# Keeping the last block's up projection in PSUM instead of an SBUF copy, with matching changes to banks, waits and PE filler matmuls

A Trainium2 kernel in raw Bass, reviewed for correctness before it was run.

## The reference

~~~python
import numpy as np
import jax
import jax.numpy as jnp
def _softmax(x, axis=-1):
    return jax.nn.softmax(x, axis=axis)
def _gelu(x):
    return jax.nn.gelu(x, approximate=True)
def _silu(x):
    return jax.nn.silu(x)
def _sigmoid(x):
    return jax.nn.sigmoid(x)
def _layernorm(x, axis=-1, eps=1e-05):
    m = jnp.mean(x, axis=axis, keepdims=True)
    v = jnp.var(x, axis=axis, keepdims=True)
    return (x - m) / jnp.sqrt(v + eps)
def _scatter_add(tgt, idx, src, axis=0):
    return tgt.at[idx].add(src)
def _segment_sum(src, seg, n):
    return jax.ops.segment_sum(src, seg, n)
kernel_name = 'mk_flamingo_gated_d2_seqx_r8_cee5df'
def setup_inputs(seed: int=0):
    np.random.seed(seed)
    _w = jnp.asarray
    def _rec_inputs():
        import jax
        import jax.numpy as jnp
        _rk = jax.random.key(seed)
        x = 7.22e-05 + 1 * jax.random.normal(jax.random.fold_in(_rk, 1), (4, 256, 128), jnp.float32)
        _lenS = 256 - jax.random.randint(jax.random.fold_in(_rk, 7), (4,), 0, max(1, 256 // 4) + 1, jnp.int32)
        _lenS2 = 64 - jax.random.randint(jax.random.fold_in(_rk, 8), (4,), 0, max(1, 64 // 4) + 1, jnp.int32)
        _ctx_1024P = jax.random.normal(jax.random.fold_in(_rk, 11), (4, 16, 128), jnp.float32)
        _ctx_1024c = jax.random.dirichlet(jax.random.fold_in(_rk, 511), 0.3 * jnp.ones((16,), jnp.float32), (4, 64))
        _ctx_1024t = jnp.einsum('bsk,bkd->bsd', _ctx_1024c, _ctx_1024P)
        _ctx_1024t = _ctx_1024t * jax.lax.rsqrt(jnp.mean(jnp.square(_ctx_1024t)) + 1e-12) * 0.953939
        ctx_1024 = 4.13588e-05 + 0.999923 * (_ctx_1024t + 0.3 * jax.random.normal(jax.random.fold_in(_rk, 611), (4, 64, 128), jnp.float32))
        _g = jax.random.normal(jax.random.fold_in(_rk, 9001), (2, 2), jnp.float32)
        _g = jnp.sign(_g) * jnp.maximum(jnp.abs(_g), 1.0) + (_g == 0) * 1.0
        g_xattn = _g[0]
        g_ffn = _g[1]
        return (x, ctx_1024, g_xattn, g_ffn)
    x, ctx_1024, g_xattn, g_ffn = _rec_inputs()
    def _L0_xattn_setup():
        import jax, jax.numpy as jnp
        import numpy as np
        B, SQ, SK, D = (4, 256, 256, 128)
        key = jax.random.key(seed)
        ks = jax.random.split(key, 8)
        s = 1.0 / np.sqrt(D)
        return {'input_seq': jax.random.normal(ks[0], (B, SQ, D), jnp.float32), 'condition_seq': jax.random.normal(ks[1], (B, SK, D), jnp.float32), 'Wq': jax.random.normal(ks[2], (D, D), jnp.float32) * s, 'bq': jnp.zeros((D,), jnp.float32), 'Wk': jax.random.normal(ks[3], (D, D), jnp.float32) * s, 'bk': jnp.zeros((D,), jnp.float32), 'Wv': jax.random.normal(ks[4], (D, D), jnp.float32) * s, 'bv': jnp.zeros((D,), jnp.float32)}
    _L0_xattn_all = _L0_xattn_setup()
    _L0_xattn_in = {k: v for k, v in _L0_xattn_all.items() if k in ('Wq', 'bq', 'Wk', 'bk', 'Wv', 'bv')}
    del _L0_xattn_all
    def _L0_ffn_setup():
        import jax, jax.numpy as jnp
        import numpy as np
        B, S, H, E, K = (4, 256, 128, 8, 2)
        key = jax.random.key(seed)
        k0, k1, k2, k3 = jax.random.split(key, 4)
        x = jax.random.normal(k0, (B, S, H), dtype=jnp.float32)
        router_w = jax.random.normal(k1, (E, H), dtype=jnp.float32) * np.float32(1.0 / np.sqrt(H))
        xav1 = np.float32(np.sqrt(2.0 / (2 * H + H)))
        w1 = jax.random.normal(k2, (E, 2 * H, H), dtype=jnp.float32) * xav1
        w2 = jax.random.normal(k3, (E, H, 2 * H), dtype=jnp.float32) * xav1
        return {'x': x, 'router_w': router_w, 'w1': w1, 'w2': w2}
    _L0_ffn_all = _L0_ffn_setup()
    _L0_ffn_in = {k: v for k, v in _L0_ffn_all.items() if k in ('router_w', 'w1', 'w2')}
    del _L0_ffn_all
    def _L1_xattn_setup():
        import jax, jax.numpy as jnp
        import numpy as np
        B, T, C, H = (4, 512, 128, 16)
        D = C // H
        def _heads(t):
            b, n, c = t.shape
            return t.reshape(b, n, H, D).transpose(0, 2, 1, 3)
        key = jax.random.key(seed)
        ks = jax.random.split(key, 10)
        s = 1.0 / np.sqrt(C)
        return {'x': jax.random.normal(ks[0], (B, T, C), jnp.float32), 'y': jax.random.normal(ks[1], (B, T, C), jnp.float32), 'Wq': jax.random.normal(ks[2], (C, C), jnp.float32) * s, 'bq': jnp.zeros((C,), jnp.float32), 'Wk': jax.random.normal(ks[3], (C, C), jnp.float32) * s, 'bk': jnp.zeros((C,), jnp.float32), 'Wv': jax.random.normal(ks[4], (C, C), jnp.float32) * s, 'bv': jnp.zeros((C,), jnp.float32), 'Wp': jax.random.normal(ks[5], (C, C), jnp.float32) * s, 'bp': jnp.zeros((C,), jnp.float32)}
    _L1_xattn_all = _L1_xattn_setup()
    _L1_xattn_in = {k: v for k, v in _L1_xattn_all.items() if k in ('Wq', 'bq', 'Wk', 'bk', 'Wv', 'bv', 'Wp', 'bp')}
    del _L1_xattn_all
    def _L1_ffn_setup():
        import jax, jax.numpy as jnp
        import numpy as np
        BLOCK = 32
        W_BITS = 4
        ACT_BITS = 16
        def act_qdq(x):
            qmax = 2.0 ** (ACT_BITS - 1) - 1.0
            scale = jnp.maximum(jnp.max(jnp.abs(x)) / qmax, 1e-12)
            return jnp.clip(jnp.round(x / scale), -qmax - 1.0, qmax) * scale
        def fixed_qdq_u16(x):
            scale = 1.0 / 65536.0
            return jnp.clip(jnp.round(x / scale), 0.0, 65535.0) * scale
        def lpbq_dequant(w):
            O, I = w.shape
            qmax = 2.0 ** (W_BITS - 1) - 1.0
            wb = w.reshape(O, I // BLOCK, BLOCK)
            s = jnp.maximum(jnp.max(jnp.abs(wb), axis=-1, keepdims=True) / qmax, 1e-12)
            wq = jnp.clip(jnp.round(wb / s), -qmax - 1.0, qmax) * s
            return wq.reshape(O, I)
        key = jax.random.key(seed)
        k1, k2, k3, k4 = jax.random.split(key, 4)
        B, S, H, I = (2, 512, 128, 384)
        x = jax.random.normal(k1, (B, S, H), jnp.float32)
        w_gate = jax.random.normal(k2, (I, H), jnp.float32) * 0.02
        w_up = jax.random.normal(k3, (I, H), jnp.float32) * 0.02
        w_down = jax.random.normal(k4, (H, I), jnp.float32) * 0.02
        return {'x': x, 'w_gate': w_gate, 'w_up': w_up, 'w_down': w_down}
    _L1_ffn_all = _L1_ffn_setup()
    _L1_ffn_in = {k: v for k, v in _L1_ffn_all.items() if k in ('w_gate', 'w_up', 'w_down')}
    del _L1_ffn_all
    return {'x': x, 'ctx_1024': ctx_1024, 'g_xattn': g_xattn, 'g_ffn': g_ffn, 'L0_xattn_Wq': _L0_xattn_in['Wq'], 'L0_xattn_bq': _L0_xattn_in['bq'], 'L0_xattn_Wk': _L0_xattn_in['Wk'], 'L0_xattn_bk': _L0_xattn_in['bk'], 'L0_xattn_Wv': _L0_xattn_in['Wv'], 'L0_xattn_bv': _L0_xattn_in['bv'], 'L0_ffn_router_w': _L0_ffn_in['router_w'], 'L0_ffn_w1': _L0_ffn_in['w1'], 'L0_ffn_w2': _L0_ffn_in['w2'], 'L1_xattn_Wq': _L1_xattn_in['Wq'], 'L1_xattn_bq': _L1_xattn_in['bq'], 'L1_xattn_Wk': _L1_xattn_in['Wk'], 'L1_xattn_bk': _L1_xattn_in['bk'], 'L1_xattn_Wv': _L1_xattn_in['Wv'], 'L1_xattn_bv': _L1_xattn_in['bv'], 'L1_xattn_Wp': _L1_xattn_in['Wp'], 'L1_xattn_bp': _L1_xattn_in['bp'], 'L1_ffn_w_gate': _L1_ffn_in['w_gate'], 'L1_ffn_w_up': _L1_ffn_in['w_up'], 'L1_ffn_w_down': _L1_ffn_in['w_down']}
def reference(x, ctx_1024, g_xattn, g_ffn, L0_xattn_Wq, L0_xattn_bq, L0_xattn_Wk, L0_xattn_bk, L0_xattn_Wv, L0_xattn_bv, L0_ffn_router_w, L0_ffn_w1, L0_ffn_w2, L1_xattn_Wq, L1_xattn_bq, L1_xattn_Wk, L1_xattn_bk, L1_xattn_Wv, L1_xattn_bv, L1_xattn_Wp, L1_xattn_bp, L1_ffn_w_gate, L1_ffn_w_up, L1_ffn_w_down):
    import jax
    import jax.numpy as jnp
    def _L0_xattn_ref(input_seq, condition_seq, Wq, bq, Wk, bk, Wv, bv):
        import jax, jax.numpy as jnp
        import numpy as np
        B, SQ, SK, D = (4, 256, 256, 128)
        q = jnp.einsum('bsd,ed->bse', input_seq, Wq) + bq
        k = jnp.einsum('btd,ed->bte', condition_seq, Wk) + bk
        v = jnp.einsum('btd,ed->bte', condition_seq, Wv) + bv
        scores = jnp.einsum('bse,bte->bst', q, k)
        attn = jax.nn.softmax(scores, axis=-1)
        attended = jnp.einsum('bst,bte->bse', attn, v)
        return attended
    def _L0_ffn_ref(x, router_w, w1, w2):
        import jax, jax.numpy as jnp
        import numpy as np
        B, S, H, E, K = (4, 256, 128, 8, 2)
        bsz, seq, hidden = x.shape
        n_experts = w1.shape[0]
        tokens = x.reshape(-1, hidden)
        T = tokens.shape[0]
        logits = tokens @ router_w.T
        topv, topi = jax.lax.top_k(logits, K)
        w = jax.nn.softmax(topv, axis=-1).astype(tokens.dtype)
        gate = jnp.zeros((T, n_experts), tokens.dtype).at[jnp.arange(T)[:, None], topi].add(w)
        out = jnp.zeros_like(tokens)
        for e in range(n_experts):
            h = jax.nn.gelu(tokens @ w1[e].T, approximate=False)
            y = h @ w2[e].T
            out = out + gate[:, e:e + 1] * y
        return out.reshape(bsz, seq, hidden)
    def _L1_xattn_ref(x, y, Wq, bq, Wk, bk, Wv, bv, Wp, bp):
        import jax, jax.numpy as jnp
        import numpy as np
        B, T, C, H = (4, 512, 128, 16)
        D = C // H
        def _heads(t):
            b, n, c = t.shape
            return t.reshape(b, n, H, D).transpose(0, 2, 1, 3)
        q = jax.nn.softmax(_heads(x @ Wq.T + bq), axis=-1)
        k = jax.nn.softmax(_heads(y @ Wk.T + bk), axis=-1)
        v = _heads(y @ Wv.T + bv)
        k_cumsum = jnp.sum(k, axis=-2, keepdims=True)
        D_inv = 1.0 / jnp.sum(q * k_cumsum, axis=-1, keepdims=True)
        kv = jnp.einsum('bhnd,bhne->bhde', k, v)
        out = q + jnp.einsum('bhnd,bhde->bhne', q, kv) * D_inv
        out = out.transpose(0, 2, 1, 3).reshape(x.shape[0], x.shape[1], C)
        return out @ Wp.T + bp
    def _L1_ffn_ref(x, w_gate, w_up, w_down):
        import jax, jax.numpy as jnp
        import numpy as np
        BLOCK = 32
        W_BITS = 4
        ACT_BITS = 16
        def act_qdq(x):
            qmax = 2.0 ** (ACT_BITS - 1) - 1.0
            scale = jnp.maximum(jnp.max(jnp.abs(x)) / qmax, 1e-12)
            return jnp.clip(jnp.round(x / scale), -qmax - 1.0, qmax) * scale
        def fixed_qdq_u16(x):
            scale = 1.0 / 65536.0
            return jnp.clip(jnp.round(x / scale), 0.0, 65535.0) * scale
        def lpbq_dequant(w):
            O, I = w.shape
            qmax = 2.0 ** (W_BITS - 1) - 1.0
            wb = w.reshape(O, I // BLOCK, BLOCK)
            s = jnp.maximum(jnp.max(jnp.abs(wb), axis=-1, keepdims=True) / qmax, 1e-12)
            wq = jnp.clip(jnp.round(wb / s), -qmax - 1.0, qmax) * s
            return wq.reshape(O, I)
        x = act_qdq(x)
        up = act_qdq(x @ lpbq_dequant(w_up).T)
        gate = act_qdq(x @ lpbq_dequant(w_gate).T)
        sig = fixed_qdq_u16(jax.nn.sigmoid(gate))
        gate = act_qdq(gate * sig)
        o = act_qdq(gate * up)
        return o @ lpbq_dequant(w_down).T
    x = x + jnp.tanh(g_xattn[0]) * _L0_xattn_ref(_layernorm(x, axis=-1), ctx_1024, L0_xattn_Wq, L0_xattn_bq, L0_xattn_Wk, L0_xattn_bk, L0_xattn_Wv, L0_xattn_bv)
    x = x + jnp.tanh(g_ffn[0]) * _L0_ffn_ref(_layernorm(x, axis=-1), L0_ffn_router_w, L0_ffn_w1, L0_ffn_w2)
    x = x + jnp.tanh(g_xattn[1]) * _L1_xattn_ref(_layernorm(x, axis=-1), ctx_1024, L1_xattn_Wq, L1_xattn_bq, L1_xattn_Wk, L1_xattn_bk, L1_xattn_Wv, L1_xattn_bv, L1_xattn_Wp, L1_xattn_bp)
    x = x + jnp.tanh(g_ffn[1]) * _L1_ffn_ref(_layernorm(x, axis=-1), L1_ffn_w_gate, L1_ffn_w_up, L1_ffn_w_down)
    return x
_drawn_inputs = setup_inputs
def setup_inputs(seed=0):
    import zlib
    import numpy as np
    out = dict(_drawn_inputs(seed))
    spreads = {'g_ffn': (-1.0, 0.6),
     'L0_xattn_bq': (0.0, 0.1),
     'L0_xattn_bk': (0.0, 0.8),
     'L0_xattn_bv': (0.0, 0.1),
     'L1_xattn_bq': (0.0, 0.8),
     'L1_xattn_bk': (0.0, 0.8),
     'L1_xattn_bv': (0.0, 0.1),
     'L1_xattn_bp': (0.0, 0.1)}
    factors = {'L1_ffn_w_gate': 8.0, 'L1_ffn_w_up': 8.0, 'L1_ffn_w_down': 8.0}
    for name, (base, spread) in spreads.items():
        noise = np.random.default_rng([zlib.crc32(name.encode()), seed]).standard_normal(out[name].shape)
        drawn = base * np.exp(spread * noise) if base else spread * noise
        out[name] = jnp.asarray(drawn.astype(out[name].dtype))
    for name, factor in factors.items():
        out[name] = (out[name] * factor).astype(out[name].dtype)
    return out
~~~

## The kernel before

This version passed the check below.

Parts that the change does not touch are left out, as marked.

~~~python
import numpy as np
D = 128
BATCH, SEQ, CTX = 4, 256, 64
TOKENS = BATCH * SEQ
HALVES = 2
HT = TOKENS // HALVES
TILES = HT // D
BPH = BATCH // HALVES
TPB = SEQ // D
EXPERTS = 8
FC = 2
HEADS, HD = 16, 8
INTER = 384
IC = INTER // D
QBLOCK = 32
NBLK = D // QBLOCK
LN_EPS = 1e-5
QMAX = 32767.0
WQMAX = 7.0
QMIN_SCALE = 1e-12
SIG_STEPS = 65536.0
ROUND = 1.5 * 2.0 ** 23
PA = {"wq": 0, "wkT": 128, "wvT": 256, "ctxT": 384, "rwT": 640, "bq": 648, "bk": 649}
PA_COLS = 650
PB = {"wqT": 0, "wkT": 128, "wvT": 256, "wpT": 384}
PB_COLS = 512
ROW = {"bv0": 0, "bq1": 128, "bk1": 256, "bv1": 384, "bp1": 512, "g": 640}
ROW_COLS = 644
G_XATTN0, G_XATTN1, G_FFN0, G_FFN1 = 0, 1, 2, 3
def build(nc, x, packa, packb, rows, experts, lpbq, gates, out):
# ... lines 31 to 35 left out
    ACT = mybir.ActivationFunctionType
    ALU = mybir.AluOpType
    X = mybir.AxisListType.X
    ctx = ExitStack()
    with ctx:
        def sb(name, shape, dt=f32):
            return ctx.enter_context(nc.sbuf_tensor(name, shape, dt))
        def sem(name):
            return ctx.enter_context(nc.semaphore(name))
        bank = [ctx.enter_context(nc.psum_tensor(f"bank{i}", [128, 512], f32)) for i in range(8)]
# ... lines 46 to 76 left out
        NUM, DEN = D, 2 * HEADS
# ... lines 78 to 84 left out
        xn = sb("xn", [128, 8, D])
        xT = sb("xT", [128, TOKENS])
        xhi = sb("xhi", [128, TOKENS], f32r)
        xlo = sb("xlo", [128, TOKENS], f32r)
        smax = sb("smax", [128, HALVES, TILES])
        ssum = sb("ssum", [128, HALVES, TILES])
# ... lines 91 to 95 left out
        NT = HALVES * TILES
# ... lines 97 to 105 left out
        ex_ = sb("ex", [128, HALVES, TILES])
        gateT = sb("gateT", [EXPERTS, TOKENS])
        NB = 4
        high_parts = sb("high_parts", [128, 6 * 512], f32r)
# ... lines 110 to 118 left out
        qe, qn, qmax, inv, qeT, ao, aoT = [], [], [], [], [], [], []
        q_exp, q_soft = sb("q_exp", [128, TOKENS]), sb("q_soft", [128, TOKENS])
        gate_rows = (q_exp, q_soft)
        for h in range(HALVES):
            qe.append(q_exp[:, h * HT:(h + 1) * HT])
            qn.append(q_soft[:, h * HT:(h + 1) * HT])
            qmax.append(sb(f"qmax{h}", [128, TILES * HEADS]))
            inv.append(sb(f"inv{h}", [128, TILES, 2, HEADS]))
            qeT.append(hidden[:, h * 512:(h + 1) * 512])
            ao.append(hidden[:, (2 + h) * 512:(3 + h) * 512])
            aoT.append(hidden[:, (4 + h) * 512:(5 + h) * 512])
        x4 = sb("x4", [128, 8, D])
        x4T = sb("x4T", [128, TOKENS])
        wb_max = sb("wb_max", [128, 3 * IC * NBLK])
        wb_s = sb("wb_s", [128, 3 * IC * NBLK])
        wb_r = sb("wb_r", [128, 3 * IC * NBLK])
        wb_i = sb("wb_i", [128, 3 * IC, D])
        wb_d = wb_i
        wT = sb("wT", [128, 3 * IC, D])
        wT_hi = sb("wT_hi", [128, 3 * IC, D], f32r)
        wT_lo = sb("wT_lo", [128, 3 * IC, D], f32r)
        nx = sb("nx", [128, TOKENS], i16)
        gq = sb("gq", [128, IC, TOKENS])
        up = sb("up", [128, IC, TOKENS])
        ng = sb("ng", [128, IC, TOKENS], i16)
        def third(t, dt=None):
            t = t if dt is None else t.bitcast(dt)
            return t.rearrange("p (c n) -> p c n", c=IC)
        nu = third(wexp[:, 0:1536], i16)
        sq = third(wexp[:, 1536:3072], u16)
        sg = third(hidden[:, 0:3072])
        pg = sg
        n3 = ng
        og = gq
        n4 = nu
        o_hi = third(high_parts[:, :])
        o_lo = third(low_parts[:, :])
        res = hidden[:, 3072:4096]
        STG = ("x", "g", "u", "p", "o")
        amax = {k: sb(f"amax_{k}", [128, 6]) for k in STG}
        amax1 = {k: sb(f"amax1_{k}", [128, 1]) for k in STG}
        gmax = {k: sb(f"gmax_{k}", [128, 1]) for k in STG}
        scale = {k: sb(f"scale_{k}", [128, 1]) for k in STG}
        step_raw = {k: sb(f"step_raw_{k}", [128, 1]) for k in STG}
        mul = {k: sb(f"mul_{k}", [128, 1]) for k in STG}
        unit = {k: sb(f"unit_{k}", [128, 1]) for k in "po"}
        per_unit = {k: sb(f"per_unit_{k}", [128, 1]) for k in "po"}
        unit["g"] = unit["u"] = scale["x"]
        per_unit["g"] = per_unit["u"] = mul["x"]
        per_scale = {k: sb(f"per_scale_{k}", [128, 1]) for k in "gup"}
        floor = {k: sb(f"floor_{k}", [128, 1]) for k in "gpo"}
# ... lines 170 to 205 left out
        pg_ready, og_ready, n3_ready = map(sem, ("pg_ready", "og_ready", "n3_ready"))
        nx_ready, xq_ready, gu_mm, gu_ready, gu_free = map(sem, ("nx_ready", "xq_ready", "gu_mm", "gu_ready", "gu_free"))
        ng_ready, sg_ready, sq_ready, nu_ready, n4_ready, ohi_ready, olo_ready = map(
            sem, ("ng_ready", "sg_ready", "sq_ready", "nu_ready", "n4_ready", "ohi_ready", "olo_ready"))
        dn_mm, res_ready, nx_high, ohi_dve, scale_ready = map(
            sem, ("dn_mm", "res_ready", "nx_high", "ohi_dve", "scale_ready"))
        CREDIT = 8
        def nd_bank(h, k):
            return bank[6 + h] if k == 0 else bank[h]
        def half(t, h):
            return t[:, h * HT:(h + 1) * HT]
# ... lines 217 to 244 left out
        def _(pool):
            steps = [0]
            def step(ins):
                steps[0] += 1
                ins.then_inc(pool_step, 1)
                return steps[0]
            def link(ins):
                pool.wait_ge(pool_step, step(ins))
            def rstd_of(n):
                pool.wait_ge(var_ready, n)
# ... lines 255 to 341 left out
        def _(act):
            act.sem_inc(gelu_done, CREDIT)
            act.sem_inc(hi_done, CREDIT)
            def evac(dst, src, ready, n, done):
                act.wait_ge(ready, n)
                act.activation(dst, src, ACT.Copy).then_inc(done, 1)
            def normalise(src, n):
                h = (n - 1) % HALVES
# ... lines 350 to 362 left out
            act.wait_ge(wqk_mm, 1)
            act.activation(wqk[:, :], bank[5][:, 0:256], ACT.Copy).then_inc(wqk_ready, 1)
            evac(half(xT, 0), bank[6][:, :], xT_mm, 1, xT_ready)
            normalise(xin, 2)
# ... lines 367 to 374 left out
            act.wait_ge(kv1_mm, 1)
            act.activation(k1[:, :, :].rearrange("p b d -> p (b d)"), bank[2][:, 0:256], ACT.Copy)
            act.activation(v1[:, :, 0:D], bank[2][:, 256:512].rearrange("p (h d) -> p h d", d=D), ACT.Copy)\
                .then_inc(k1_ready, 1)
            for h in range(HALVES):
                normalise(x2, 3 + h)
                evac(half(xhi, h), bank[h][:, :], xT_mm, 3 + h, xhi_ready)
            act.wait_ge(k1_soft, 1)
            act.activation(k1e[:, :, :], k1[:, :, :], ACT.Exp).then_inc(k1_soft, 1)
# ... lines 384 to 386 left out
            act.wait_ge(gateT_mm, 1)
            act.activation(half(gateT, 0), bank[2][0:EXPERTS, :], ACT.Copy).then_inc(gateT_ready[0], 1)
            def gelu(u, j):
                act.wait_ge(z_ready, CREDIT + u + 1)
                act.wait_ge(gated, CREDIT + u - NB + 1)
                act.activation(ge[j % NB][:, :], bank[4 + j % NB][:, :], ACT.Gelu).then_inc(gelu_done, 1)
            def high(u, j):
                act.wait_ge(gated, CREDIT + u + 1)
                act.wait_ge(y_done, CREDIT + u - NB + 1)
                act.activation(h_hi[j % NB][:, :], hm[j % NB][:, :], ACT.Copy).then_inc(hi_done, 1)
            def units(i, last):
                for j in range(8):
# ... lines 399 to 402 left out
            act.wait_ge(first_rows_mm, 1)
            act.activation(half(gate_rows[0], 0), bank[2][:, :], ACT.Copy).then_inc(rows_in[0], 8)
            with act.Fori(0, EXPERTS // 2 - 1) as i:
                units(i, False)
            units(EXPERTS // 2 - 1, True)
            evac(half(yT, 0), bank[0][:, :], y_done, CREDIT + 30, yT_ready)
            act.activation(warm[:, 1:2], row[0:1, 0:1], ACT.Exp)
            evac(half(yT, 1), bank[1][:, :], y_done, CREDIT + 32, yT_ready)
            for c in range(IC):
                act.wait_ge(wT_mm, c + 1)
                src = bank[2 + c % 2][:, 0:IC * D].rearrange("p (c d) -> p c d", d=D)
                k = slice(IC * c, IC * c + IC)
                act.activation(wT_hi[:, k, :], src, ACT.Copy)
                act.activation(wT[:, k, :], src, ACT.Copy).then_inc(wT_ready, 1)
            for h in range(HALVES):
                normalise(x3, 5 + h)
                evac(half(xT, h), bank[6 + h][:, :], xT_mm, 5 + h, xT_ready)
            for h in range(HALVES):
                act.wait_ge(q_sub, h + 1)
                act.activation(qe[h][:, :], qe[h][:, :], ACT.Exp).then_inc(qe_ready, 1)
                evac(qeT[h], bank[4 + h][:, :], qeT_mm, h + 1, qeT_ready)
            for h in range(HALVES):
                evac(aoT[h], bank[4 + h][:, :], aoT_mm, h + 1, aoT_ready)
            act.activation(warm[:, 0:1], row[0:1, 0:1], ACT.Sigmoid)
            for h in range(HALVES):
                normalise(x4, 7 + h)
            for h in range(HALVES):
                evac(half(x4T, h), bank[4 + h][:, :], x4T_mm, h + 1, x4T_ready)
            act.wait_ge(mul_ready["x"], 1)
            for h in range(HALVES):
                act.wait_ge(xT_mm, 7 + h)
                act.activation(half(nx, h), bank[6 + h][:, :], ACT.Copy, scale=mul["x"][:, :]).then_inc(xq_ready, 1)
            def product(n):
                c, h = n // HALVES, n % HALVES
                dst = gq if c < IC else up
                act.wait_ge(gu_mm, n + 1)
                act.activation(half(dst[:, c % IC, :], h), bank[n % 6][:, :], ACT.Copy).then_inc(gu_ready, 1)
            for n in range(IC * HALVES + 3):
                product(n)
            act.wait_ge(mul_ready["g"], 1)
            for c in range(IC):
                act.activation(ng[:, c, :], gq[:, c, :], ACT.Copy, scale=mul["g"][:, :]).then_inc(ng_ready, 1)
                act.wait_ge(ng_ready, c + 1)
                act.wait_ge(scale_ready, 1)
                act.activation(sg[:, c, :], ng[:, c, :], ACT.Sigmoid, scale=scale["g"][:, :])\
                    .then_inc(sg_ready, 1)
                for k in range((2, 1, 0)[c]):
                    product(IC * HALVES + 3 + 2 * c + k)
                if c > 0:
                    act.wait_ge(sg_ready, c + 1)
                    act.activation(sq[:, c, :], sg[:, c, :], ACT.Copy, scale=SIG_STEPS).then_inc(sq_ready, 1)
            act.wait_ge(mul_ready["u"], 1)
            for c in range(IC):
                act.activation(nu[:, c, :], up[:, c, :], ACT.Copy, scale=mul["u"][:, :]).then_inc(nu_ready, 1)
            act.wait_ge(mul_ready["p"], 1)
            for c in range(1, IC):
                act.activation(n3[:, c, :], pg[:, c, :], ACT.Copy, scale=mul["p"][:, :]).then_inc(n3_ready, 1)
            act.wait_ge(mul_ready["o"], 1)
            for n in range(1, IC * HALVES):
                c, h = n // HALVES, n % HALVES
                act.activation(half(n4[:, c, :], h), half(og[:, c, :], h), ACT.Copy, scale=mul["o"][:, :])\
                    .then_inc(n4_ready, 1)
                if h == 1:
                    act.wait_ge(n4_ready, n)
                    act.activation(half(o_hi[:, c, :], h), half(n4[:, c, :], h), ACT.Copy).then_inc(ohi_ready, 1)
        @block.vector
        def _(dve):
            steps = [0]
            def step(ins):
                steps[0] += 1
                ins.then_inc(dve_step, 1)
                return steps[0]
            def link(ins):
                dve.wait_ge(dve_step, step(ins))
            dve.memset(zero16[:, :], 0.0).then_inc(zero_ready, 1)
            dve.sem_inc(gated, CREDIT)
            dve.sem_inc(lo_done, CREDIT)
            def statistics(src, h):
                for t in range(TILES):
                    m = step(dve.bn_stats(stats[:, h, t, :], src[:, h * TILES + t, :]))
                dve.wait_ge(dve_step, m)
                for t in range(TILES):
                    m = step(dve.bn_aggr(mv[:, h, t, :], stats[:, h, t, :]))
                dve.wait_ge(dve_step, m)
                dve.tensor_scalar(var[:, h, :], mv[:, h, :, 1], LN_EPS, None, ALU.add).then_inc(var_ready, 1)
# ... lines 488 to 498 left out
            def weight_scales():
                dve.wait_ge(lpbq_in, 16)
                link(dve.tensor_reduce(wb_max[:, :], wq4[:, :, :].rearrange("p c (b k) -> p (c b) k", k=QBLOCK),
                                       X, ALU.max, apply_absolute_value=True))
                link(dve.tensor_scalar(wb_s[:, :], wb_max[:, :], 1.0 / WQMAX, QMIN_SCALE, ALU.mult, ALU.max))
                dve.reciprocal(wb_r[:, :], wb_s[:, :]).then_inc(wb_scale, 1)
            def scores(h):
                s = bank[h][:, 0:TILES * CTX].rearrange("p (t c) -> p t c", c=CTX)
                dve.wait_ge(s_mm, h + 1)
                link(dve.tensor_reduce(smax[:, h, :], s, X, ALU.max))
                dve.tensor_tensor(sc[:, h, :, :], s, smax[:, h, :].unsqueeze(2).broadcast_to([128, TILES, CTX]),
                                  ALU.subtract).then_inc(s_sub, 1)
# ... lines 511 to 524 left out
            def low_tokens(h):
                dve.wait_ge(xhi_ready, h + 1)
                dve.tensor_tensor(half(xlo, h), bank[h][:, :], half(xhi, h).bitcast(f32), ALU.subtract)\
                    .then_inc(xlo_ready, 1)
            def route(h):
# ... lines 530 to 639 left out
            def q_less_max(h):
                dve.wait_ge(q_mm, h + 1)
                link(dve.tensor_reduce(qmax[h][:, :], by_head(bank[h]), X, ALU.max))
                dve.tensor_tensor(by_head(qe[h]), by_head(bank[h]), qmax[h][:, :].unsqueeze(2).broadcast_to(wide),
                                  ALU.subtract).then_inc(q_sub, 1)
# ... lines 645 to 651 left out
            def attention(h):
                for t in range(TILES):
                    k = t // TPB
                    dve.wait_ge(inv_ready, h * BPH + k + 1)
                    n = step(dve.tensor_tensor(by_head(ao[h])[:, t * HEADS:(t + 1) * HEADS, :],
                                               nd(h, k)[:, t % TPB, 0:NUM].rearrange("p (a c) -> p a c", c=HD),
                                               inv[h][:, t, 0, :].unsqueeze(2).broadcast_to([128, HEADS, HD]),
# ... lines 659 to 691 left out
            def tokens_max(column, t):
                step(dve.tensor_reduce(amax["x"][:, column:column + 1], t.rearrange("p t d -> p (t d)"),
                                       X, ALU.max, apply_absolute_value=True))
            statistics(x4, 1)
            dve.wait_ge(xn_ready, 7)
            dve.wait_ge(xn_act, 7)
            tokens_max(0, tiles(xn, 0))
            normalise(x4, 8)
            dve.wait_ge(xn_ready, 8)
            tokens_max(1, tiles(xn, 1)[:, 0:TILES // 2, :])
            dve.wait_ge(xn_act, 8)
            tokens_max(2, tiles(xn, 1)[:, TILES // 2:, :])
            def max_over(k, n):
                dve.wait_ge(dve_step, steps[0])
                dve.tensor_reduce(amax1[k][:, :], amax[k][:, 0:n], X, ALU.max).then_inc(amax_ready[k], 1)
            def multiplier(k):
                dve.wait_ge(gmax_ready[k], 1)
                link(dve.tensor_scalar(step_raw[k][:, :], gmax[k][:, :], 1.0 / QMAX, floor[k][:, :],
                                       ALU.mult, ALU.max))
                dve.reciprocal(mul[k][:, :], step_raw[k][:, :]).then_inc(mul_ready[k], 1)
            def product_of(out, a, b, n, c=None):
                dve.wait_ge(dve_step, n)
                return step(dve.tensor_scalar(out[:, :], a[:, :], b[:, :], c, ALU.mult,
                                              *(() if c is None else (ALU.mult,))))
            def scaled(out, a, b, n):
                dve.wait_ge(dve_step, n)
                return step(dve.tensor_scalar(out[:, :], a[:, :], b, None, ALU.mult))
            def product_max(k, n):
                base, t = (0, gq) if k == "g" else (IC * HALVES, up)
                dve.wait_ge(gu_ready, base + n + 1)
                step(dve.tensor_reduce(amax[k][:, n:n + 1], half(t[:, n // HALVES, :], n % HALVES),
                                       X, ALU.max, apply_absolute_value=True))
            def chunk_max(k, t, c, n):
                dve.wait_ge(dve_step, n)
                step(dve.tensor_reduce(amax[k][:, c:c + 1], t[:, c, :], X, ALU.max, apply_absolute_value=True))
            max_over("x", 3)
            dve.wait_ge(gmax_ready["x"], 1)
            link(dve.tensor_scalar(scale["x"][:, :], gmax["x"][:, :], 1.0 / QMAX, QMIN_SCALE, ALU.mult, ALU.max))
            dve.reciprocal(mul["x"][:, :], scale["x"][:, :]).then_inc(mul_ready["x"], 1)
            dve.wait_ge(mul_ready["x"], 1)
            n = scaled(floor["g"], mul["x"], QMIN_SCALE, steps[0])
            for h in range(HALVES):
                dve.wait_ge(xq_ready, h + 1)
                dve.tensor_copy(half(xhi, h), half(nx, h)).then_inc(nx_high, 1)
                dve.wait_ge(nx_high, h + 1)
                dve.tensor_tensor(half(xlo, h), half(nx, h), half(xhi, h).bitcast(f32), ALU.subtract)\
                    .then_inc(nx_ready, 1)
            for n in range(IC * HALVES):
                product_max("g", n)
            max_over("g", IC * HALVES)
            multiplier("g")
            dve.tensor_tensor(scale["g"][:, :], step_raw["g"][:, :], unit["g"][:, :], ALU.mult).then_inc(scale_ready, 1)
            def sigmoid_steps(c):
                dve.wait_ge(sg_ready, c + 1)
                return step(dve.tensor_scalar(sq[:, c, :], sg[:, c, :], SIG_STEPS, None, ALU.mult))
            def gate_product(c, n):
                if n:
                    dve.wait_ge(dve_step, n)
                return step(dve.tensor_tensor(pg[:, c, :], ng[:, c, :], sq[:, c, :], ALU.mult))
            product_max("u", 0)
            dve.wait_ge(scale_ready, 1)
            dve.wait_ge(mul_ready["g"], 1)
            n = scaled(unit["p"], scale["g"], 1.0 / SIG_STEPS, steps[0])
            n = product_of(per_scale["g"], mul["g"], per_unit["g"], n - 1)
            product_max("u", 1)
            n = scaled(per_unit["p"], per_scale["g"], SIG_STEPS, n)
# ... lines 758 to 761 left out
            n = gate_product(0, n)
            product_max("u", 4)
            chunk_max("p", pg, 0, n)
            product_max("u", 5)
            dve.wait_ge(sq_ready, 1)
            m = gate_product(1, None)
            max_over("u", IC * HALVES)
            chunk_max("p", pg, 1, m)
            dve.wait_ge(sq_ready, 2)
            m = gate_product(2, None)
            multiplier("u")
            chunk_max("p", pg, 2, m)
            max_over("p", IC)
            n = product_of(scale["u"], step_raw["u"], unit["u"], m)
            dve.wait_ge(mul_ready["u"], 1)
            product_of(per_scale["u"], mul["u"], per_unit["u"], m)
            multiplier("p")
            dve.wait_ge(mul_ready["p"], 1)
            last = [step(dve.tensor_scalar(n3[:, 0, :], pg[:, 0, :], mul["p"][:, :], None, ALU.mult))]
            n = product_of(scale["p"], step_raw["p"], unit["p"], steps[0] - 1)
            m = product_of(per_scale["p"], mul["p"], per_unit["p"], steps[0] - 2)
            dve.wait_ge(nu_ready, 1)
            dve.wait_ge(dve_step, last[0])
            def gated_up(c):
                return step(dve.tensor_tensor(og[:, c, :], n3[:, c, :], nu[:, c, :], ALU.mult))
            last = [gated_up(0)]
            n = product_of(unit["o"], scale["p"], scale["u"], n)
            m = product_of(per_unit["o"], per_scale["p"], per_scale["u"], m)
            for c in range(1, IC):
                dve.wait_ge(n3_ready, c)
                dve.wait_ge(nu_ready, c + 1)
                last.append(gated_up(c))
                if c == 1:
                    scaled(floor["o"], per_unit["o"], QMIN_SCALE, m)
                chunk_max("o", og, c - 1, last[c - 1])
            chunk_max("o", og, IC - 1, last[IC - 1])
            max_over("o", IC)
            multiplier("o")
            dve.tensor_scalar(tscale[:, :], step_raw["o"][:, :], unit["o"][:, :], tg[:, G_FFN1:G_FFN1 + 1],
                              ALU.mult, ALU.mult)
            dve.wait_ge(mul_ready["o"], 1)
            for n in range(IC * HALVES):
                c, h = n // HALVES, n % HALVES
                whole, hi = half(n4[:, c, :], h), half(o_hi[:, c, :], h)
                if n == 0:
                    link(dve.tensor_scalar(whole, half(og[:, c, :], h), mul["o"][:, :], None, ALU.mult))
                else:
                    dve.wait_ge(n4_ready, n)
                if h == 0:
                    dve.tensor_copy(hi, whole).then_inc(ohi_dve, 1)
                    dve.wait_ge(ohi_dve, c + 1)
                else:
                    dve.wait_ge(ohi_ready, c + 1)
                dve.tensor_tensor(half(o_lo[:, c, :], h), whole, hi.bitcast(f32), ALU.subtract)\
# ... lines 816 to 822 left out
        def _(pe):
            pe.sem_inc(z_ready, CREDIT)
            pe.sem_inc(y_done, CREDIT)
            mm = pe.matmul
            def keep_warm(b, n):
                for _ in range(n):
                    mm(bank[b][:, 0:256], zero16[:, 0:128], zero16[:, 0:256], start=True, stop=True)
            WARM_XN = {1: (4, 2), 2: (4, 0), 3: (0, 0), 4: (1, 25), 5: (7, 0), 6: (7, 0), 7: (1, 4), 8: (1, 20)}
            def transposes(dst, src, h, which=range(TILES)):
                for t in which:
                    last = pe.transpose(dst[:, t * 128:(t + 1) * 128], src[:, h * TILES + t, :], ident[:, :])
                return last
            def normalised(dst, n):
                keep_warm(*WARM_XN[n])
                h = (n - 1) % HALVES
                pe.wait_ge(xn_ready, n)
                transposes(dst, xn, h, range(TILES // 2))
                pe.wait_ge(xn_act, n)
                transposes(dst, xn, h, range(TILES // 2, TILES)).then_inc(xT_mm, 1)
            def three(dst, whi, wlo, xh, xl, start, stop, low_ready=None):
                mm(dst, whi, xh, start=start, stop=False)
                mm(dst, wlo, xh, start=False, stop=False)
                if low_ready:
                    pe.wait_ge(*low_ready)
                return mm(dst, whi, xl, start=False, stop=stop)
            def bias_rows(dst, k):
                for part in (row_hi, row_lo):
                    mm(dst[:, :], ones_r[:, :], part[:, k, :].unsqueeze(1).broadcast_to([1, TILES, D]),
                       start=(part is row_hi), stop=False)
            def context_rows(dst, w, bias):
                mm(dst, ones[0:1, 0:128], bias.unsqueeze(1).broadcast_to([1, HALVES, D]), start=True, stop=False)
                for h in range(HALVES):
                    last = mm(dst[:, h * D:(h + 1) * D], A("ctxT", 256)[:, h * 128:(h + 1) * 128], w,
                              start=False, stop=(h == HALVES - 1))
                return last
            def score_bias(h):
                b = slice(h * BPH * CTX, (h + 1) * BPH * CTX)
                mm(bank[h][:, 0:TILES * CTX], A("bq", 1).broadcast_to([128, 128]),
                   kT[:, b].unsqueeze(1).broadcast_to([128, TPB, BPH * CTX]), start=True, stop=False)
            def score_products(h):
                s = bank[h][:, 0:TILES * CTX]
# ... lines 864 to 870 left out
            def attend(h):
# ... lines 872 to 876 left out
                last.then_inc(prT_mm, 1)
                keep_warm(5 + 2 * h, 3)
                pe.wait_ge(prT_ready, h + 1)
                for k in range(TPB):
                    for b in range(BPH):
                        rows_ = slice(b * CTX, (b + 1) * CTX)
                        last = mm(bank[4 + 2 * h + b][:, k * D:(k + 1) * D], prT[rows_, h, k, :], v0[rows_, h, :],
                                  start=True, stop=True)
                last.then_inc(pv_mm, 1)
            pe.wait_ge(zero_ready, 1)
            keep_warm(7, 15)
            pe.wait_ge(const_ready, 1)
            pe.wait_ge(row_in, 16)
            mm(bank[2][:, 0:4], ones[0:1, 0:128], R("g", 4), start=True, stop=True).then_inc(g_mm, 1)
            pe.wait_ge(pa_in, 16)
            mm(bank[0][:, 0:256], A("wkT", D), A("ctxT", 256), start=True, stop=True).then_inc(kT_mm, 1)
            keep_warm(7, 2)
            pe.wait_ge(kT_ready, 1)
            mm(bank[5][:, 0:256], A("wq", D), kT[:, :], start=True, stop=True).then_inc(wqk_mm, 1)
            normalised(bank[6], 1)
            score_bias(0)
            keep_warm(4, 1)
            pe.wait_ge(wqk_ready, 1)
            score_products(0)
            normalised(bank[7], 2)
            score_bias(1)
            context_rows(bank[3][:, 0:256], A("wvT", D), R("bv0")).then_inc(v0_mm, 1)
            score_products(1)
            pe.wait_ge(tg_ready, 1)
            pe.wait_ge(v0_ready, 1)
            attend(0)
            attend(1)
            pe.wait_ge(pb_in, 16)
            context_rows(bank[2][:, 0:256], B("wkT"), R("bk1"))
            context_rows(bank[2][:, 256:512], B("wvT"), R("bv1")).then_inc(kv1_mm, 1)
            for h in range(HALVES):
                pe.wait_ge(s_sub, h + 1)
                if h == 0:
                    keep_warm(0, 20)
                normalised(bank[h], 3 + h)
            def logits(h):
                pe.wait_ge(xlo_ready, h + 1)
                for t in range(TILES):
                    k = slice(h * HT + t * D, h * HT + (t + 1) * D)
                    at = t * EXPERTS
                    last = three(bank[2 + h][:, at:at + EXPERTS], xhi[:, k], xlo[:, k], rw_hi[:, :], rw_lo[:, :],
                                 True, True)
                last.then_inc(lg_mm, 1)
            def z_unit(u, j, e):
                odd, h, c = (j // 4) % 2, (j // 2) % 2, j % 2
                if j % 4 == 0:
                    pe.wait_ge(w1_split, e + 1)
                pe.wait_ge(gelu_done, CREDIT + u - NB + 1)
                k = slice(c * D, (c + 1) * D)
                three(bank[4 + j % NB][:, :], w_hi[odd][:, k], w_lo[odd][:, k], half(xhi, h), half(xlo, h),
                      True, True).then_inc(z_ready, 1)
            def y_unit(u, j, e, last):
                odd, h, c = (j // 4) % 2, (j // 2) % 2, j % 2
                if j % 4 == 0:
                    pe.wait_ge(w2_split, e + 1)
                pe.wait_ge(hi_done, CREDIT + u + 1)
                k = slice(256 + c * D, 256 + (c + 1) * D)
                b = j % NB
                three(bank[h][:, :], w_hi[odd][:, k], w_lo[odd][:, k], h_hi[b][:, :], h_lo[b][:, :],
                      False, last and j // 4 == 1 and c == 1, (lo_done, CREDIT + u + 1)).then_inc(y_done, 1)
            def experts_to_tokens(h):
# ... lines 943 to 960 left out
            for h in range(HALVES):
                mm(bank[h][:, :], zero16[:, 0:128], zero16[:, :], start=True, stop=False)
            def gate_columns(h):
                pe.wait_ge(lg_read, h + 1)
# ... lines 965 to 971 left out
            def first_rows(h):
                pe.wait_ge(gateT_ready[h], 1)
                mm(bank[2 + h][:, :], first[:, :], half(gateT, h), start=True, stop=True).then_inc(first_rows_mm, 1)
            keep_warm(7, 2)
            gate_columns(1)
            first_rows(0)
            keep_warm(7, 8)
            first_rows(1)
            keep_warm(7, 2)
            with pe.Fori(0, EXPERTS // 2 - 1) as i:
                units(i, False)
            units(EXPERTS // 2 - 1, True)
            pe.wait_ge(wb_ready, 1)
            for c in range(IC):
                if c == 2:
                    experts_to_tokens(1)
                if c >= 2:
                    keep_warm(6, 4)
                    pe.wait_ge(wT_ready, c - 1)
                for k in range(IC):
                    last = pe.transpose(bank[2 + c % 2][:, k * D:(k + 1) * D], wb_i[:, IC * c + k, :], ident[:, :])
                last.then_inc(wT_mm, 1)
            def key_products():
                pe.wait_ge(k1_soft, 3)
                for k in range(BPH):
                    rows_ = slice(k * CTX, (k + 1) * CTX)
                    for h in range(HALVES):
                        last = mm(bank[2 + k][:, h * (D + 1):(h + 1) * (D + 1)], k1[rows_, h, :], v1[rows_, h, :],
                                  start=True, stop=True)
                    last.then_inc(kv_mm, 1)
            for h in range(HALVES):
                bias_rows(bank[h], 0)
            keep_warm(6, 7)
            for h in range(HALVES):
                normalised(bank[6 + h], 5 + h)
# ... lines 1007 to 1015 left out
            for h in range(HALVES):
# ... lines 1017 to 1020 left out
                if h == 0:
                    keep_warm(7, 3)
                else:
                    pe.wait_ge(kv_raw_ready, BPH)
                    for k in range(HALVES):
# ... lines 1026 to 1028 left out
                for t in range(TILES):
                    at = (t % TPB) * (NUM + DEN)
                    last = mm(nd_bank(h, t // TPB)[:, at:at + NUM + DEN], qeT[h][:, t * D:(t + 1) * D],
                              kv[:, h * BPH + t // TPB, :], start=True, stop=True)
                    if t % TPB == TPB - 1:
                        last.then_inc(nd_mm, 1)
            for h in range(HALVES):
                keep_warm(5, 2 * h)
                pe.wait_ge(ao_ready, h + 1)
                for t in range(TILES):
                    last = pe.transpose(bank[4 + h][:, t * D:(t + 1) * D], ao[h][:, t * D:(t + 1) * D], ident[:, :])
                last.then_inc(aoT_mm, 1)
                keep_warm(5 - h, 3)
                pe.wait_ge(aoT_ready, h + 1)
                for t in range(TILES):
                    last = mm(bank[2 + h][:, t * D:(t + 1) * D], aoT[h][:, t * D:(t + 1) * D], B("wpT"),
                              start=False, stop=(t == TILES - 1))
                last.then_inc(proj_mm, 1)
            for h in range(HALVES):
                keep_warm(1, 3)
                pe.wait_ge(x4_ready, h + 1)
                transposes(bank[4 + h], x4, h).then_inc(x4T_mm, 1)
            for h in range(HALVES):
                normalised(bank[6 + h], 7 + h)
            keep_warm(1, 20)
            pe.wait_ge(wT_split, IC)
            pe.wait_ge(x4T_ready, HALVES)
            for n in range(2 * IC * HALVES):
                c, h = n // HALVES, n % HALVES
                w = c + IC if c < IC else c - IC
                if n < HALVES:
                    pe.wait_ge(nx_high, h + 1)
                if n >= 6:
                    pe.wait_ge(gu_ready, n - 5)
                three(bank[n % 6][:, :], wT_hi[:, w, :], wT_lo[:, w, :], half(xhi, h), half(xlo, h),
                      True, True, (nx_ready, h + 1)).then_inc(gu_mm, 1)
            pe.wait_ge(n3_ready, IC - 1)
            keep_warm(0, 24)
            pe.wait_ge(amax_ready["o"], 1)
            keep_warm(0, 20)
            for n in range(IC * HALVES):
                c, h = n // HALVES, n % HALVES
                pe.wait_ge((ohi_dve, ohi_ready)[h], c + 1)
                last = three(bank[6 + h][:, :], wT_hi[:, 2 * IC + c, :], wT_lo[:, 2 * IC + c, :],
                             half(o_hi[:, c, :], h), half(o_lo[:, c, :], h), c == 0, c == IC - 1,
                             (olo_ready, n + 1))
                if c == IC - 1:
                    last.then_inc(dn_mm, 1)
def kernel(**inputs):
    import concourse.bacc as _bacc
    from concourse import mybir as _mybir
    from concourse.bass_utils import run_bass_kernel_spmd as _run
    a = {k: np.asarray(v) for k, v in inputs.items()}
    def chunks(w):
        return w.reshape(-1, D, w.shape[1]).transpose(1, 0, 2)
    packa = np.concatenate([a["L0_xattn_Wq"], a["L0_xattn_Wk"].T, a["L0_xattn_Wv"].T,
                            a["ctx_1024"].reshape(BATCH * CTX, D).T, a["L0_ffn_router_w"].T,
                            a["L0_xattn_bq"][:, None], a["L0_xattn_bk"][:, None]], axis=1)
    packb = np.concatenate([a[f"L1_xattn_W{k}"].T for k in "qkvp"], axis=1)
    rows = np.concatenate([a["L0_xattn_bv"], a["L1_xattn_bq"], a["L1_xattn_bk"], a["L1_xattn_bv"],
                           a["L1_xattn_bp"], a["g_xattn"], a["g_ffn"]])[None]
# ... lines 1090 to 1098 left out
    args = [nc.dram_tensor(k, v.shape, _mybir.dt.from_np(v.dtype), kind="ExternalInput").ap()
            for k, v in arrays.items()]
    out = nc.dram_tensor("out", (D, TOKENS), _mybir.dt.float32, kind="ExternalOutput").ap()
    gates = nc.dram_tensor("gates", (EXPERTS, TOKENS), _mybir.dt.float32).ap()
# ... lines 1103 to 1106 left out
~~~

## The change

The last block's up projection no longer goes through the SBUF buffer `up`. Its six products stay in banks 0 to 5, the Vector engine takes the absolute maxima straight from PSUM, and the Scalar engine quantises from PSUM into `nu` one half-chunk at a time. This removes six evacuations and a [128, 3, 1024] buffer. The PE's filler matmuls move to bank 6 so that they do not touch banks holding live products.

~~~diff
--- before.py
+++ after.py
@@ -138,9 +138,8 @@
         wT_hi = sb("wT_hi", [128, 3 * IC, D], f32r)
         wT_lo = sb("wT_lo", [128, 3 * IC, D], f32r)
         nx = sb("nx", [128, TOKENS], i16)
         gq = sb("gq", [128, IC, TOKENS])
-        up = sb("up", [128, IC, TOKENS])
         ng = sb("ng", [128, IC, TOKENS], i16)
         def third(t, dt=None):
             t = t if dt is None else t.bitcast(dt)
             return t.rearrange("p (c n) -> p c n", c=IC)
@@ -431,30 +430,26 @@
             act.wait_ge(mul_ready["x"], 1)
             for h in range(HALVES):
                 act.wait_ge(xT_mm, 7 + h)
                 act.activation(half(nx, h), bank[6 + h][:, :], ACT.Copy, scale=mul["x"][:, :]).then_inc(xq_ready, 1)
-            def product(n):
-                c, h = n // HALVES, n % HALVES
-                dst = gq if c < IC else up
+            for n in range(IC * HALVES):
                 act.wait_ge(gu_mm, n + 1)
-                act.activation(half(dst[:, c % IC, :], h), bank[n % 6][:, :], ACT.Copy).then_inc(gu_ready, 1)
-            for n in range(IC * HALVES + 3):
-                product(n)
+                act.activation(half(gq[:, n // HALVES, :], n % HALVES), bank[n][:, :], ACT.Copy)\
+                    .then_inc(gu_ready, 1)
             act.wait_ge(mul_ready["g"], 1)
             for c in range(IC):
                 act.activation(ng[:, c, :], gq[:, c, :], ACT.Copy, scale=mul["g"][:, :]).then_inc(ng_ready, 1)
                 act.wait_ge(ng_ready, c + 1)
                 act.wait_ge(scale_ready, 1)
                 act.activation(sg[:, c, :], ng[:, c, :], ACT.Sigmoid, scale=scale["g"][:, :])\
                     .then_inc(sg_ready, 1)
-                for k in range((2, 1, 0)[c]):
-                    product(IC * HALVES + 3 + 2 * c + k)
                 if c > 0:
                     act.wait_ge(sg_ready, c + 1)
                     act.activation(sq[:, c, :], sg[:, c, :], ACT.Copy, scale=SIG_STEPS).then_inc(sq_ready, 1)
             act.wait_ge(mul_ready["u"], 1)
-            for c in range(IC):
-                act.activation(nu[:, c, :], up[:, c, :], ACT.Copy, scale=mul["u"][:, :]).then_inc(nu_ready, 1)
+            for n in range(IC * HALVES):
+                act.activation(half(nu[:, n // HALVES, :], n % HALVES), bank[n][:, :], ACT.Copy,
+                               scale=mul["u"][:, :]).then_inc(nu_ready, 1)
             act.wait_ge(mul_ready["p"], 1)
             for c in range(1, IC):
                 act.activation(n3[:, c, :], pg[:, c, :], ACT.Copy, scale=mul["p"][:, :]).then_inc(n3_ready, 1)
             act.wait_ge(mul_ready["o"], 1)
@@ -716,12 +711,15 @@
             def scaled(out, a, b, n):
                 dve.wait_ge(dve_step, n)
                 return step(dve.tensor_scalar(out[:, :], a[:, :], b, None, ALU.mult))
             def product_max(k, n):
-                base, t = (0, gq) if k == "g" else (IC * HALVES, up)
-                dve.wait_ge(gu_ready, base + n + 1)
-                step(dve.tensor_reduce(amax[k][:, n:n + 1], half(t[:, n // HALVES, :], n % HALVES),
-                                       X, ALU.max, apply_absolute_value=True))
+                if k == "g":
+                    dve.wait_ge(gu_ready, n + 1)
+                    unit_ = half(gq[:, n // HALVES, :], n % HALVES)
+                else:
+                    dve.wait_ge(gu_mm, IC * HALVES + n + 1)
+                    unit_ = bank[n][:, :]
+                step(dve.tensor_reduce(amax[k][:, n:n + 1], unit_, X, ALU.max, apply_absolute_value=True))
             def chunk_max(k, t, c, n):
                 dve.wait_ge(dve_step, n)
                 step(dve.tensor_reduce(amax[k][:, c:c + 1], t[:, c, :], X, ALU.max, apply_absolute_value=True))
             max_over("x", 3)
@@ -779,18 +777,18 @@
             dve.wait_ge(mul_ready["p"], 1)
             last = [step(dve.tensor_scalar(n3[:, 0, :], pg[:, 0, :], mul["p"][:, :], None, ALU.mult))]
             n = product_of(scale["p"], step_raw["p"], unit["p"], steps[0] - 1)
             m = product_of(per_scale["p"], mul["p"], per_unit["p"], steps[0] - 2)
-            dve.wait_ge(nu_ready, 1)
+            dve.wait_ge(nu_ready, HALVES)
             dve.wait_ge(dve_step, last[0])
             def gated_up(c):
                 return step(dve.tensor_tensor(og[:, c, :], n3[:, c, :], nu[:, c, :], ALU.mult))
             last = [gated_up(0)]
             n = product_of(unit["o"], scale["p"], scale["u"], n)
             m = product_of(per_unit["o"], per_scale["p"], per_scale["u"], m)
             for c in range(1, IC):
                 dve.wait_ge(n3_ready, c)
-                dve.wait_ge(nu_ready, c + 1)
+                dve.wait_ge(nu_ready, HALVES * (c + 1))
                 last.append(gated_up(c))
                 if c == 1:
                     scaled(floor["o"], per_unit["o"], QMIN_SCALE, m)
                 chunk_max("o", og, c - 1, last[c - 1])
@@ -911,9 +909,9 @@
             context_rows(bank[2][:, 256:512], B("wvT"), R("bv1")).then_inc(kv1_mm, 1)
             for h in range(HALVES):
                 pe.wait_ge(s_sub, h + 1)
                 if h == 0:
-                    keep_warm(0, 20)
+                    keep_warm(6, 20)
                 normalised(bank[h], 3 + h)
             def logits(h):
                 pe.wait_ge(xlo_ready, h + 1)
                 for t in range(TILES):
@@ -1057,16 +1055,16 @@
                 c, h = n // HALVES, n % HALVES
                 w = c + IC if c < IC else c - IC
                 if n < HALVES:
                     pe.wait_ge(nx_high, h + 1)
-                if n >= 6:
-                    pe.wait_ge(gu_ready, n - 5)
-                three(bank[n % 6][:, :], wT_hi[:, w, :], wT_lo[:, w, :], half(xhi, h), half(xlo, h),
+                if n >= IC * HALVES:
+                    pe.wait_ge(gu_ready, n - IC * HALVES + 1)
+                three(bank[n % (IC * HALVES)][:, :], wT_hi[:, w, :], wT_lo[:, w, :], half(xhi, h), half(xlo, h),
                       True, True, (nx_ready, h + 1)).then_inc(gu_mm, 1)
             pe.wait_ge(n3_ready, IC - 1)
-            keep_warm(0, 24)
+            keep_warm(6, 24)
             pe.wait_ge(amax_ready["o"], 1)
-            keep_warm(0, 20)
+            keep_warm(6, 20)
             for n in range(IC * HALVES):
                 c, h = n // HALVES, n % HALVES
                 pe.wait_ge((ohi_dve, ohi_ready)[h], c + 1)
                 last = three(bank[6 + h][:, :], wT_hi[:, 2 * IC + c, :], wT_lo[:, 2 * IC + c, :],
~~~

## The check

The check is the build for the chip, then a run in the instruction-level simulator with its race detector on. The run must end, and the outputs must be finite and agree with the reference within bounds. The ways it can end:

A. it passes
B. a data race: two accesses to the same memory (SBUF, PSUM or DRAM) that nothing orders, a PSUM bank conflict among them
C. a semaphore race: a wait that different increments can meet, or an increment or clear that is not ordered with a wait and can change what the wait sees
D. deadlock or hang: instructions wait on each other for ever, whether the build finds the cycle, the simulator stops, or the run times out
E. NaN or inf turns up in an output or on the way
F. wrong values: finite, but they differ from the reference by more than the check allows
G. a read of memory that was never written or still holds another tile's data, or an access out of bounds
H. the build refuses the kernel: no space, an operand or instruction that the hardware rules do not allow, or a check of the builder such as low-precision accumulation
I. the chip stops the program with an error

## The review, before the run

**Up products in PSUM.** PE writes product n into `bank[n % (IC * HALVES)]`, so products 6 to 11 reuse banks 0 to 5.
- Reuse is guarded by `pe.wait_ge(gu_ready, n - IC * HALVES + 1)`. For n = 6 it asks for 1 and for n = 11 it asks for 6. ACT now gives exactly six `gu_ready` increments, one per gate evacuation. Safe.
- DVE reads `bank[n]` after `dve.wait_ge(gu_mm, IC * HALVES + n + 1)`, that is 7 to 12, and PE increments `gu_mm` twelve times. Safe.
- ACT reads `bank[n]` for `nu` only after `mul_ready["u"]`. That follows `max_over("u", ...)`, which waits on `dve_step` for all six maxima, so ACT and DVE do not meet in a bank.
- No cycle: PE needs only gate evacuations, and those need only earlier `gu_mm` values.

**`nu_ready`.** There are now six increments. DVE waits for 2, then 4 and 6, which match chunks 0, 1 and 2. `n4` aliases `nu`, and its writes still follow all `gated_up` reads through `mul_ready["o"]`. Safe.

**Shapes and dtypes.** `bank[n][:, :]` is 512 wide and so is each half of `nu`. A PSUM fp32 source with a pointer scale into i16 is the form `nx` already uses. No visible line still uses `up`. Numerics are unchanged, since the same fp32 values are read from PSUM instead of a copy.

**Fillers before the down projection.** `keep_warm(6, 24)` and the later `keep_warm(6, 20)` write bank 6, which last held the transposes for `normalised(bank[6 + h], 7 + h)`. ACT read them into `nx`; DVE waited on `xq_ready` and raised `nx_high`, and PE waited on `nx_high`. The first down matmul has start set and overwrites the zeros. Safe.

**Filler after the first attention: the place that deserves the least trust.** The same substitution is made in the loop that follows `attend(1)`:

`pe.wait_ge(s_sub, h + 1)` / `if h == 0: keep_warm(6, 20)` / `normalised(bank[h], 3 + h)`

The old filler wrote bank 0. The `s_sub` wait covers that bank, because DVE had finished with the scores there. Bank 6 has another tenant at this point.

`attend(h)` writes its attention-times-value products to `bank[4 + 2 * h + b][:, k * D:(k + 1) * D]`. For h = 1 and b = 0 that is bank 6, columns 0 to 255. The group ends with `last.then_inc(pv_mm, 1)`, and a consumer on another engine must read those columns after `pv_mm` reaches 2 to form the second half of `x2`.

`keep_warm` issues `mm(bank[b][:, 0:256], ..., start=True, stop=True)` from `zero16`, so it writes zeros over exactly those 256 columns.

Between the `pv_mm` increment and this filler, PE waits only on `pb_in` (a DMA) and on `s_sub` at 1, and it runs two `context_rows` calls that contain no wait. `s_sub` 1 was raised before the probabilities of half 0 existed. None of these can follow the read of bank 6. The first wait that depends on `x2` is `xn_ready` 3, inside `normalised`, after the filler.

The read and the twenty writes are therefore unordered on one PSUM bank. The Trainium skill's PSUM page says that a TensorE write meeting another engine's access in the same bank and quadrant is a collision that nothing arbitrates. Even without overlap, the reader would probably find zeros for one batch of half 1. The race detector should report this before any output comparison.

The omitted lines cannot repair it. The PE code from `attend(1)`'s last increment to the filler is shown whole, and a wait on the consumer's side cannot hold PE back.

Chances: A 4%, B 88%, C 1%, D 1%, E 1%, F 3%, G 1%, H 1%, I 0%.

Forecast: B

## The result

The version failed with a data race.

~~~text
PsumBankConflict: PSUM bank conflict (core 0): DVE READ(bank6) and the earlier PE WRITE(bank6) both use PSUM bank 6, partitions 0-31, and nothing orders them: the earlier instruction is PE instruction #88 and engine DVE is only synchronized with PE instructions through #62. Two engines may not access one 2048-byte PSUM bank within the same 32-partition quadrant at the same time, reads included and whether or not their bytes overlap (here partitions 0-127 on PE and 0-127 on DVE): the bank is one single-ported RAM per partition and the hardware does not arbitrate. On trn2 the NEFF runs to completion and NRT reports TRAINIUM_NC_ERROR_TYPE_PSUM_COLLISION (NRT_EXEC_COMPLETED_WITH_ERR, code 1004), a colliding read can return corrupted data and a colliding Activation or DVE write is mostly dropped; measured for every pairing of a PE write, an Activation read or write and a DVE read or write in one block, clean across quadrants and across banks. Order the two with a semaphore wait, or put them on different banks. (neuron-cc's scheduler fences such pairs, in a pass concourse does not run; Tile serializes the accesses to each PSUM bank.)
Prior Instruction I-1268 :  PE Matmult out=[dt.float32@bank6_set:[[512, 128], [1, 256]]] in=[dt.float16@zero16_set:[[512, 128], [1, 256]], dt.float16@zero16_set:[[512, 128], [1, 128]]] start_tensor_calc=True stop_tensor_calc=True tile_size=(128, 128) tile_position=(0, 0) 
Current Instruction I-638 : DVE TensorScalarPtr wait:S[pv_mm]>=2 out=[dt.float32@x2_set+512:[[1024, 128], [1, 128]]] in=[dt.float32@bank6_set:[[512, 128], [1, 128]], dt.float32@ssum_set+4:[[8, 128], [1, 1]], dt.float32@xin_set+512:[[1024, 128], [1, 128]]] op0=AluOpType.mult reverse0=False op1=AluOpType.add reverse1=False apply_transpose=False is_tensor_scalar_addr=False is_scalar_tensor_tensor=True is_tensor_tensor_scan=False negate_second_output=False 
~~~

## The repair

A later version passed the same check. Against the failing version:

~~~diff
--- before.py
+++ after.py
@@ -904,19 +904,19 @@
             pe.wait_ge(v0_ready, 1)
             attend(0)
             attend(1)
             pe.wait_ge(pb_in, 16)
             context_rows(bank[2][:, 0:256], B("wkT"), R("bk1"))
             context_rows(bank[2][:, 256:512], B("wvT"), R("bv1")).then_inc(kv1_mm, 1)
             for h in range(HALVES):
                 pe.wait_ge(s_sub, h + 1)
                 if h == 0:
-                    keep_warm(6, 20)
+                    keep_warm(0, 20)
                 normalised(bank[h], 3 + h)
             def logits(h):
                 pe.wait_ge(xlo_ready, h + 1)
                 for t in range(TILES):
                     k = slice(h * HT + t * D, h * HT + (t + 1) * D)
                     at = t * EXPERTS
                     last = three(bank[2 + h][:, at:at + EXPERTS], xhi[:, k], xlo[:, k], rw_hi[:, :], rw_lo[:, :],
                                  True, True)
                 last.then_inc(lg_mm, 1)
~~~

## Why

**The fault.** One line of the change causes it: `keep_warm(6, 20)` in place of `keep_warm(0, 20)`, in the loop that follows `attend(1)`. `keep_warm` issues `mm(bank[b][:, 0:256], zero16[:, 0:128], zero16[:, 0:256], start=True, stop=True)`, so it overwrites columns 0 to 255 of bank 6 with zeros.

Those columns still hold results. `attend(h)` writes its products to `bank[4 + 2 * h + b][:, k * D:(k + 1) * D]`. With h = 1 and b = 0 this is bank 6, columns 0 to 127 for k = 0 and 128 to 255 for k = 1. `last.then_inc(pv_mm, 1)` then announces them.

**The order of events.**
- On PE, the last product of `attend(1)` raises `pv_mm` to 2. PE goes on to a wait on `pb_in`, two `context_rows` calls, `pe.wait_ge(s_sub, h + 1)` with h = 0, and the twenty fillers.
- On DVE, the reader waits for `pv_mm` >= 2 and then reads bank 6.
- None of these waits depends on that read. `pb_in` is a DMA's semaphore. `s_sub` reached 1 when DVE had finished subtracting the maxima in `scores(0)`, long before `attend(1)`.

**How the message fits.** The prior instruction is a PE matmul from `zero16` into 256 columns of bank 6, which is a filler. The current one is a DVE operation with `wait:S[pv_mm]>=2` that reads 128 columns of bank 6 and writes `x2_set+512`. `x2` has tiles of 128, so offset 512 is tile 4, the first tile of half 1. The operand `ssum_set+4` agrees: half 1, tile 0.

The instruction numbers fit as well, if waits are not counted as instructions. If #62 is the last product of `attend(1)`, two `context_rows` calls of three matmuls each reach #68, and twenty fillers reach #88. The reported write would then be the last filler. Omitted lines before `attend(1)` prevent a full count, so this is a consistency check, not proof.

**The repair.** It is one line, `keep_warm(6, 20)` back to `keep_warm(0, 20)`, and it is a cure. Bank 0 held the scores of half 0. DVE reads them in `tensor_reduce` and then in the `tensor_tensor` that ends with `.then_inc(s_sub, 1)`. PE waits for that value just before the filler, so the bank is free by a real semaphore. The next use of bank 0, `normalised(bank[h], 3 + h)`, is PE's own and overwrites the zeros. Bank 6 keeps its products until DVE has read them.

**What has nothing to do with it.** The repaired version passes with all the rest of the change in place: the up products left in PSUM, the halved `nu` writes, the new `gu_ready` and `nu_ready` counts, and the two later fillers on bank 6 before the down projection. The up products are made far later in PE's program, so they gave this early filler no need to leave bank 0.

**Not settled.** No output of the failing version was compared, so the size of the numerical damage is not run. It is also not shown whether the two later fillers had to leave bank 0.

## On a chip

Yes, it can do harm on a chip: the Trainium skill's page "PSUM — Partial Sum Buffer" says that a PE write meeting a VectorE read in one bank and quadrant raises `PSUM_COLLISION` (status 1004) and that the colliding reader mostly gets wrong data. By the code alone, even without an overlap in time, fillers that run before the read replace the attention products of one batch in half 1 with zeros. Neither was run on a chip.

## The review in hindsight

The review named the line, the bank and the class. The deciding step was to ask who lived in bank 6 at each of the three places where the filler moved, instead of accepting the move once. It worked out `bank[4 + 2 * h + b]` for h = 1, b = 0 and set columns 0 to 255 against the 256 columns that `keep_warm` writes.

It then listed every PE wait between the `pv_mm` increment and the filler and showed that none could follow the read. It also argued that the left-out consumer could not help, because "a wait on the consumer's side cannot hold PE back". The consumer was inferred from `pv_mm` and `x2`; the message confirms a DVE read that waits for `pv_mm` >= 2 and writes `x2`.

The parts it called safe, namely the up products in PSUM, the `nu_ready` counts and the later fillers on bank 6, are unchanged in the version that passes.

## What to carry to other kernels

A filler matmul is a real PSUM write: when its bank changes, find that bank's last tenant at that point of the program and the wait that proves its reader has finished. Check each call site separately, since in this kernel bank 6 was free at two of the three places and live at the third. A wait that freed the old bank need not cover the new one. The engine that overwrites the bank must itself wait for something that follows the read; the consumer's wait for the data does not protect the data from being overwritten.
